# A change to a kernel

A Trainium2 kernel in Tile for eight cores. Each change is traced through the code before it is run; then its result is given, and at the end why.

## The inputs

From the reference program:

~~~python
kernel_name = 'mk_conv_preact_d1_conv_nchw256_988218'
_drawn_inputs = setup_float32
def setup_float32(seed: int = 0):
    np.random.seed(seed)
    _w = jnp.asarray
    def _rec_inputs():
        import jax
        import jax.numpy as jnp
        _gk = jax.random.key(0)
        x = -0.000125 + 0.9999 * jax.random.normal(jax.random.fold_in(_gk, 1), (8, 256, 128, 128), jnp.float32)
        return x
    x = _rec_inputs()
    def _L0_conv_setup():
        import jax, jax.numpy as jnp
        import numpy as np
        B, C, H, W = (8, 256, 128, 128)
        HEADS = 16
        HEADC = C // HEADS
        EPS = 1e-05
        def _layernorm(x, w, b):
            mean = jnp.mean(x, axis=-1, keepdims=True)
            std = jnp.std(x, axis=-1, keepdims=True, ddof=1)
            return (x - mean) / (std + EPS) * w + b
        key = jax.random.key(0)
        k1, k2 = jax.random.split(key)
        x = jax.random.normal(k1, (B, C, H, W), dtype=jnp.float32)
        w_qkv = jax.random.normal(k2, (3 * C, C), dtype=jnp.float32) * (1.0 / np.sqrt(C))
        b_qkv = jnp.zeros((3 * C,), dtype=jnp.float32)
        kln_w = jnp.ones((HEADS, HEADC), dtype=jnp.float32)
        kln_b = jnp.zeros((HEADS, HEADC), dtype=jnp.float32)
        vln_w = jnp.ones((HEADS, HEADC), dtype=jnp.float32)
        vln_b = jnp.zeros((HEADS, HEADC), dtype=jnp.float32)
        return {'x': x, 'w_qkv': w_qkv, 'b_qkv': b_qkv, 'kln_w': kln_w, 'kln_b': kln_b, 'vln_w': vln_w, 'vln_b': vln_b}
    _L0_conv_all = _L0_conv_setup()
    _L0_conv_in = {k: v for k, v in _L0_conv_all.items() if k in ('w_qkv', 'b_qkv', 'kln_w', 'kln_b', 'vln_w', 'vln_b', )}
    del _L0_conv_all
    return {
        "x": x,
        "L0_conv_w_qkv": _L0_conv_in["w_qkv"],
        "L0_conv_b_qkv": _L0_conv_in["b_qkv"],
        "L0_conv_kln_w": _L0_conv_in["kln_w"],
        "L0_conv_kln_b": _L0_conv_in["kln_b"],
        "L0_conv_vln_w": _L0_conv_in["vln_w"],
        "L0_conv_vln_b": _L0_conv_in["vln_b"],
    }
def setup_float32(seed=0):
    import zlib
    import numpy as np
    out = dict(_drawn_inputs(seed))
    spreads = {'L0_conv_b_qkv': (0.0, 0.1),
     'L0_conv_kln_w': (1.0, 0.2),
     'L0_conv_kln_b': (0.0, 0.1),
     'L0_conv_vln_w': (1.0, 0.2),
     'L0_conv_vln_b': (0.0, 0.1)}
    factors = {}
    for name, (base, spread) in spreads.items():
        noise = np.random.default_rng([zlib.crc32(name.encode()), seed]).standard_normal(out[name].shape)
        drawn = base * np.exp(spread * noise) if base else spread * noise
        out[name] = jnp.asarray(drawn.astype(out[name].dtype))
    for name, factor in factors.items():
        out[name] = (out[name] * factor).astype(out[name].dtype)
    return out
def setup_inputs():
    return {k: jnp.asarray(v).astype(jnp.bfloat16) for k, v in setup_float32(0).items()}
~~~

## The kernel

This version passes the check below.

~~~python
import ml_dtypes
import numpy as np
import concourse.bass as bass
from concourse import libnrt, mybir
from concourse.libnrt import get_dma_mask_from_physical
BF = mybir.dt.bfloat16
F32 = mybir.dt.float32
AF = mybir.ActivationFunctionType
ALU = mybir.AluOpType
AX = mybir.AxisListType
ET = mybir.EngineType
B, C, HW = 8, 256, 16384
NCORE = 8
TOK = HW // NCORE
HEADS, D = 16, 16
NS = 8
CT = 512
FREE_INC = 2
NX = 3
LAG = 7
NG = 2
GN_EPS, LN_EPS = 1e-5, 1e-5
def input_shard_spec():
    return {"x": (None, None, ("core_a", "core_b", "hbm"), None)}
def _constants():
    p = np.arange(128)
    dh_d, dh_h = p // 8, p % 8
    ho_h, ho_o = p // 16, p % 16
    same = (dh_h[:, None] == dh_h[None, :]).astype(np.float32)
    rm = np.zeros((16, 16), np.float32)
    rm[:15, :15] = np.eye(15)
    rm[15, :15] = -1
    b = {}
    for side, base in (("q", 0), ("k", 16), ("v", 32)):
        m = np.zeros((3, 128, 128), np.float32)
        for row in range(384):
            h, w = row // 48, row % 48 - base
            if 0 <= w < 16:
                for d in range(16):
                    center = 0.0 if side == "q" else 1 / 16
                    m[row // 128, row % 128, d * 8 + h] = (d == w) - center
        b["P" + side] = m.transpose(1, 0, 2).reshape(128, 384)
    b["mask"] = same
    b["ident"] = np.eye(128, dtype=np.float32)
    esel = (dh_d[:, None] == np.arange(16)[None, :]).astype(np.float32)
    b["esel"] = esel
    eselT = np.zeros((128, 128), np.float32)
    eselT[:16] = esel.T
    b["eselT"] = eselT
    ones2 = np.zeros((128, 128), np.float32)
    ones2[:2] = 1
    b["ones2"] = ones2
    par = np.zeros((128, 2, 128), np.float32)
    for a in range(2):
        for j in range(128):
            par[8 * a + dh_h[j], a, j] = 1
    b["parsel"] = par.reshape(128, 256)
    f = {}
    f["dmask"] = esel
    f["rc"] = same * rm[dh_d][:, dh_d]
    f["rb"] = same * (dh_d[None, :] == 15)
    hsame = (ho_h[:, None] == dh_h[None, :]).astype(np.float32)
    f["rmnat"] = hsame * rm[ho_o][:, dh_d]
    f["e15nat"] = hsame * (dh_d[None, :] == 15)
    f["ident32"] = np.eye(128, dtype=np.float32)
    g = (p[:, None] // 8 == np.arange(16)[None, :]).astype(np.float32)
    f["gm"] = g / (8 * NCORE)
    gT = np.zeros((128, 128), np.float32)
    gT[:16] = g.T
    f["gmT"] = gT
    sel = np.zeros((128, 2), np.float32)
    sel[0, 0] = sel[1, 1] = 1
    f["rowsel"] = sel
    def pack(t):
        at, off = {}, 0
        for n, v in t.items():
            at[n] = (off, off + v.shape[1])
            off += v.shape[1]
        return at, np.concatenate(list(t.values()), axis=1)
    return pack(b), pack(f)
def kernel(tc, ins, outs):
    nc = tc.nc
    out = outs[0]
    x_in, w_in = ins["x"], ins["L0_conv_w_qkv"]
    b_in = ins["L0_conv_b_qkv"]
    V, A, T, G, S = nc.vector, nc.scalar, nc.tensor, nc.gpsimd, nc.sync
    (bat, btab), (fat, ftab) = _constants()
    bdram = nc.inline_tensor(btab.astype(ml_dtypes.bfloat16), name="ctab_b")
    fdram = nc.inline_tensor(ftab.astype(np.float32), name="ctab_f")
    with (
        tc.sbuf_pool(name="main", bufs=1) as mp,
        tc.sbuf_pool(name="work", bufs=2) as wp,
        tc.psum_pool(name="kvps", bufs=2) as kvpp,
        tc.psum_pool(name="gps", bufs=1) as gpp,
        tc.psum_pool(name="ops", bufs=2) as opp,
        tc.psum_pool(name="sps", bufs=1) as spp,
    ):
        xt = [mp.tile([128, 2, TOK], BF, name=f"x{b}") for b in range(B)]
        xn = [mp.tile([128, 2, TOK], BF, name=f"xn{i}") for i in range(NX)]
        NY = 2
        yb = [mp.tile([128, 16, 128], BF, name=f"y{i}") for i in range(NY)]
        slot = [mp.tile([128, 7, CT], BF, name=f"slot{i}") for i in range(NS)]
        gr = [mp.tile([16, 8, 256], BF, name=f"gr{i}") for i in range(NG)]
        gnr = [mp.tile([16, 8, 4], F32, name=f"gnr{i}") for i in range(B)]
        ctb = mp.tile([128, btab.shape[1]], BF, name="ctb")
        ctf = mp.tile([128, ftab.shape[1]], F32, name="ctf")
        wnat = mp.tile([128, 6, 256], BF, name="wnat")
        WT = mp.tile([128, 2, 512], BF, name="WT")
        Wq2 = mp.tile([128, 2, 256], BF, name="Wq2")
        bq2 = mp.tile([128, 2], BF, name="bq2")
        BvT = mp.tile([128, 2, 128], BF, name="BvT")
        biasm = mp.tile([128, 512], BF, name="biasm")
        lnw = mp.tile([16, 4, 16], BF, name="lnw")
        bnat = mp.tile([16, 48], BF, name="bnat")
        vnat = mp.tile([128, 2, 2], BF, name="vnat")
        brow = mp.tile([2, 768], BF, name="brow")
        tok = mp.tile([16, 1], F32, name="tok")
        gneps = mp.tile([16, 1], F32, name="gneps")
        act0 = mp.tile([16, 1], F32, name="act0")
        cb = lambda n: ctb[:, bat[n][0] : bat[n][1]]
        cf = lambda n: ctf[:, fat[n][0] : fat[n][1]]
        pid = S.partition_id()
        xsrc = [x_in[b].rearrange("(a p) h w -> p a (h w)", p=128) for b in range(B)]
        for a in range(2):
            S.dma_start(out=xt[0][:, a, :], in_=xsrc[0][:, a, :])
        A.dma_start(out=wnat[:], in_=w_in[:, :].rearrange("(t p) c -> p t c", p=128))
        A.dma_start(out=ctb[:], in_=bdram[:, :])
        A.dma_start(out=ctf[:], in_=fdram[:, :])
        with nc.allow_non_contiguous_dma(reason="small parameter vectors"):
            for i, n in enumerate(("kln_w", "kln_b")):
                A.dma_start(out=lnw[:, i, :], in_=ins["L0_conv_" + n][:, :])
            A.dma_start(out=bnat[:], in_=b_in[:].rearrange("(h w) -> h w", w=48))
            for i, n in enumerate(("vln_w", "vln_b")):
                A.dma_start(
                    out=vnat[:, :, i],
                    in_=ins["L0_conv_" + n][:, :].rearrange("(a h) o -> (h o) a", a=2),
                )
            A.dma_start(out=brow[:], in_=b_in[:].rearrange("(o n) -> o n", o=1).broadcast_to([2, 768]))
        for b in range(1, B):
            S.dma_start(out=xt[b][:], in_=xsrc[b])
        V.memset(gneps[:], GN_EPS)
        V.memset(tok[:], 0.0)
        A.activation(out=act0[:], in_=gneps[:], func=AF.Sqrt)
        V.memset(biasm[:], 0.0)
        def small(shape, name, dt=F32):
            return spp.tile(shape, dt, name=name, tag="s")
        stS, st2, stb = {}, {}, {}
        def gn_stats(b):
            s6 = wp.tile([128, 2, 4, 6], F32, name="s6")
            mv = wp.tile([128, 2, 2], F32, name="mv")
            for a in range(2):
                for q in range(4):
                    V.bn_stats(out=s6[:, a, q, :], in_=xt[b][:, a, q * 512 : (q + 1) * 512])
                    if q < 3:
                        yield
                V.bn_aggr(out=mv[:, a, :], in_=s6[:, a, :, :])
                if a == 0:
                    yield
            e2 = wp.tile([128, 2, 1], F32, name="e2")
            V.tensor_tensor(out=e2[:], in0=mv[:, :, 0:1], in1=mv[:, :, 0:1], op=ALU.mult)
            V.tensor_tensor(out=mv[:, :, 1:2], in0=mv[:, :, 1:2], in1=e2[:], op=ALU.add)
            yield
            ps = small([16, 4], "psgn")
            T.matmul(ps[:], lhsT=cf("gm"), rhs=mv[:].rearrange("p a s -> p (a s)"), start=True, stop=True)
            yield
            s = wp.tile([16, 4], F32, name="gns")
            V.tensor_copy(out=s[:], in_=ps[:])
            inc = cc.remote_dma_broadcast_einops(gnr[b][:], s[:], remote_sem=cc.sems[b], repeat="R p f -> S p R f")
            cc.wait_inc(cc.sems[b], inc, acquire=[gnr[b][:]])
        def gn_finish(b):
            r = wp.tile([16, 4], F32, name="gnred")
            V.tensor_reduce(out=r[:], in_=gnr[b][:].rearrange("p r f -> p f r"), axis=AX.X, op=ALU.add)
            rv = r[:].rearrange("p (a s) -> p a s", s=2)
            m2 = wp.tile([16, 2, 1], F32, name="gnm2")
            V.tensor_tensor(out=m2[:], in0=rv[:, :, 0:1], in1=rv[:, :, 0:1], op=ALU.mult)
            V.tensor_tensor(out=m2[:], in0=rv[:, :, 1:2], in1=m2[:], op=ALU.subtract)
            st = wp.tile([16, 2, 2], F32, name="gnst")
            A.activation(out=m2[:], in_=m2[:], func=AF.Sqrt, bias=gneps[:])
            if b:
                yield
            V.reciprocal(out=st[:, :, 0:1], in_=m2[:])
            V.scalar_tensor_tensor(
                out=st[:, :, 1:2], in0=rv[:, :, 0:1], scalar=-1.0, in1=st[:, :, 0:1], op0=ALU.mult, op1=ALU.mult
            )
            if b:
                yield
            ps = small([128, 4], "psst")
            T.matmul(ps[:], lhsT=cf("gmT")[0:16, :], rhs=st[:].rearrange("p a s -> p (a s)"), start=True, stop=True)
            if b:
                yield
            sb = wp.tile([128, 2, 2], F32, name="stb")
            V.tensor_copy(out=sb[:].rearrange("p a s -> p (a s)"), in_=ps[:])
            n = 4 if b == 0 else 1
            w = TOK // n
            for q in range(n):
                for a in range(2):
                    V.tensor_scalar(
                        out=xn[b % NX][:, a, q * w : (q + 1) * w],
                        in0=xt[b][:, a, q * w : (q + 1) * w],
                        scalar1=sb[:, a, 0:1],
                        scalar2=sb[:, a, 1:2],
                        op0=ALU.mult,
                        op1=ALU.add,
                    )
                    yield
        def setup_kv_weights():
            for ct in range(2):
                ps = small([128, 2, 2, 128], "psw")
                for si, side in enumerate("kv"):
                    for a in range(2):
                        for rt in range(3):
                            T.matmul(
                                ps[:, si, a, :],
                                lhsT=wnat[:, a * 3 + rt, ct * 128 : (ct + 1) * 128],
                                rhs=cb("P" + side)[:, rt * 128 : (rt + 1) * 128],
                                start=rt == 0,
                                stop=rt == 2,
                            )
                A.activation(out=WT[:, ct, :], in_=ps[:].rearrange("p s a j -> p (s a j)"), func=AF.Copy)
            bc = wp.tile([2, 512], F32, name="bc", bufs=1)
            bs = wp.tile([2, 16], F32, name="bs", bufs=1)
            hi = wp.tile([2, 512], BF, name="bhi", bufs=1)
            lo = wp.tile([2, 512], F32, name="blo", bufs=1)
            bview = brow[:].rearrange("p (h w) -> p h w", w=48)
            for si in range(2):
                src = bview[:, :, 16 * (si + 1) : 16 * (si + 2)]
                V.tensor_reduce(out=bs[:], in_=src, axis=AX.X, op=ALU.add)
                V.tensor_scalar(out=bs[:], in0=bs[:], scalar1=1 / 16, scalar2=None, op0=ALU.mult)
                for a in range(2):
                    V.tensor_tensor(
                        out=bc[:, si * 256 + a * 128 : si * 256 + (a + 1) * 128].rearrange("p (d h) -> p h d", h=8),
                        in0=src[:, a * 8 : (a + 1) * 8, :],
                        in1=bs[:, a * 8 : (a + 1) * 8].rearrange("p (h o) -> p h o", o=1).broadcast_to([2, 8, 16]),
                        op=ALU.subtract,
                    )
            V.tensor_copy(out=hi[:], in_=bc[:])
            V.tensor_tensor(out=lo[:], in0=bc[:], in1=hi[:], op=ALU.subtract)
            V.tensor_scalar(out=lo[:], in0=lo[:], scalar1=cf("rowsel")[0:2, 1:2], scalar2=None, op0=ALU.mult)
            V.scalar_tensor_tensor(
                out=biasm[0:2, :], in0=hi[:], scalar=cf("rowsel")[0:2, 0:1], in1=lo[:], op0=ALU.mult, op1=ALU.add
            )
        def setup_out_weights():
            for a in range(2):
                ps = small([128, 48], "pspar")
                T.matmul(
                    ps[:, 0:32],
                    lhsT=cb("parsel")[0:16, a * 128 : (a + 1) * 128],
                    rhs=lnw[:, 0:2, :].rearrange("p i d -> p (i d)"),
                    start=True,
                    stop=True,
                )
                T.matmul(
                    ps[:, 32:48],
                    lhsT=cb("parsel")[0:16, a * 128 : (a + 1) * 128],
                    rhs=bnat[:, 0:16],
                    start=True,
                    stop=True,
                )
                pm = wp.tile([128, 3, 16], F32, name="pm")
                V.tensor_tensor(
                    out=pm[:],
                    in0=ps[:].rearrange("p (i d) -> p i d", d=16),
                    in1=cf("dmask").rearrange("p (i d) -> p i d", i=1).broadcast_to([128, 3, 16]),
                    op=ALU.mult,
                )
                pc = wp.tile([128, 3], F32, name="pc")
                V.tensor_reduce(out=pc[:], in_=pm[:], axis=AX.X, op=ALU.add)
                ps2 = small([128, 256], "pswq")
                for rt in range(3):
                    T.matmul(
                        ps2[:],
                        lhsT=cb("Pq")[:, rt * 128 : (rt + 1) * 128],
                        rhs=wnat[:, a * 3 + rt, :],
                        start=rt == 0,
                        stop=rt == 2,
                    )
                uv = wp.tile([128, 2, 257], F32, name="uv", bufs=1)
                wq = wp.tile([128, 257], F32, name="wqp", bufs=1)
                V.tensor_scalar(out=wq[:, 0:256], in0=ps2[:], scalar1=1 / HW, scalar2=None, op0=ALU.mult)
                V.tensor_scalar(out=wq[:, 256:257], in0=pc[:, 2:3], scalar1=1 / HW, scalar2=None, op0=ALU.mult)
                for i in range(2):
                    V.tensor_scalar(out=uv[:, i, :], in0=wq[:], scalar1=pc[:, i : i + 1], scalar2=None, op0=ALU.mult)
                ps3 = small([128, 257], "pswq2")
                T.matmul(ps3[:], lhsT=cf("rc"), rhs=uv[:, 0, :], start=True, stop=False)
                T.matmul(ps3[:], lhsT=cf("rb"), rhs=uv[:, 1, :], start=False, stop=True)
                V.tensor_copy(out=Wq2[:, a, :], in_=ps3[:, 0:256])
                V.tensor_copy(out=bq2[:, a : a + 1], in_=ps3[:, 256:257])
                xv = wp.tile([128, 128], F32, name="xv", bufs=1)
                vf = wp.tile([128, 2], F32, name="vf", bufs=1)
                V.tensor_copy(out=vf[:], in_=vnat[:, a, :])
                V.tensor_scalar(out=xv[:], in0=cf("rmnat"), scalar1=vf[:, 0:1], scalar2=None, op0=ALU.mult)
                V.scalar_tensor_tensor(
                    out=xv[:], in0=cf("e15nat"), scalar=vf[:, 1:2], in1=xv[:], op0=ALU.mult, op1=ALU.add
                )
                ps4 = small([128, 128], "psbv")
                T.matmul(ps4[:], lhsT=xv[:], rhs=cf("ident32"), start=True, stop=True)
                V.tensor_copy(out=BvT[:, a, :], in_=ps4[:])
        gtile = {}
        ysq = {}
        def kv_project(j, pr):
            b, g = j // 4, j % 4
            if pr == 0:
                ysq[j] = (yb[j % NY], wp.tile([128, 16, 128], BF, name="sq"))
            y, sq = ysq[j]
            ps = kvpp.tile([128, 2, 512], F32, name="kv")
            for t in range(2):
                at = g * 512 + pr * 256 + t * 128
                T.matmul(ps[:, t, :], lhsT=cb("ones2"), rhs=biasm[:], start=True, stop=False)
                for ct in range(2):
                    T.matmul(
                        ps[:, t, :],
                        lhsT=xn[b % NX][:, ct, at : at + 128],
                        rhs=WT[:, ct, :],
                        start=False,
                        stop=ct == 1,
                    )
            A.activation(
                out=sq[:, pr * 8 : pr * 8 + 8, :],
                in_=ps[:].rearrange("p t (s j) -> p (t s) j", j=128),
                func=AF.Square,
            )
            A.activation(
                out=y[:, pr * 8 : pr * 8 + 8, 0:120],
                in_=ps[:].rearrange("p t (s j) -> p (t s) j", j=128)[:, :, 0:120],
                func=AF.Copy,
            )
        sdev = {}
        def kv_sum(j):
            sq = ysq[j][1]
            t1 = wp.tile([128, 16, 64], BF, name="t1", bufs=1)
            V.tensor_tensor(out=t1[:], in0=sq[:, :, 0:64], in1=sq[:, :, 64:128], op=ALU.add)
            t2 = wp.tile([128, 16, 32], BF, name="t2", bufs=1)
            V.tensor_tensor(out=t2[:], in0=t1[:, :, 0:32], in1=t1[:, :, 32:64], op=ALU.add)
            t3 = wp.tile([128, 16, 16], BF, name="t3", bufs=1)
            V.tensor_tensor(out=t3[:], in0=t2[:, :, 0:16], in1=t2[:, :, 16:32], op=ALU.add)
            ss = wp.tile([128, 16, 8], F32, name="ss")
            V.tensor_tensor(out=ss[:], in0=t3[:, :, 0:8], in1=t3[:, :, 8:16], op=ALU.add)
            sd = wp.tile([128, 16, 8], F32, name="sd")
            A.activation(out=sd[:], in_=ss[:], func=AF.Sqrt, scale=1 / 15)
            sdev[j] = sd
        def kv_scale(j):
            y, sd = ysq[j][0], sdev[j]
            V.tensor_scalar(out=y[:, :, 120:128], in0=sd[:], scalar1=LN_EPS, scalar2=None, op0=ALU.add)
            yv = y[:].rearrange("p (t s a) j -> p t s a j", s=2, a=2)
            pr = wp.tile([128, 4, 2, 8], F32, name="pr")
            rp = wp.tile([128, 4, 2, 8], BF, name="rp")
            V.tensor_tensor(out=pr[:], in0=yv[:, :, 0, :, 120:128], in1=yv[:, :, 1, :, 120:128], op=ALU.mult)
            with nc.allow_low_precision(reason="bf16 operand of the scaling"):
                V.reciprocal(out=rp[:], in_=pr[:])
            for a in range(2):
                ka = y[:].rearrange("p (t s a) (d h) -> p t s a d h", s=2, a=2, h=8)[:, :, 0, a]
                V.tensor_tensor(
                    out=ka,
                    in0=ka,
                    in1=rp[:, :, a, :].rearrange("p t (o h) -> p t o h", o=1).broadcast_to([128, 4, 16, 8]),
                    op=ALU.mult,
                )
        def kv_gram(j):
            b, g, y = j // 4, j % 4, ysq[j][0]
            if g == 0:
                gtile[b] = gpp.tile([128, 2, 128], F32, name="gacc")
            for t in range(4):
                for a in range(2):
                    first = g == 0 and t == 0 and a == 0
                    last = g == 3 and t == 3
                    T.matmul(
                        gtile[b][:, a, :],
                        lhsT=y[:, t * 4 + 2 + a, :],
                        rhs=y[:, t * 4 + a, :],
                        start=first,
                        stop=last,
                        skip_group_check=True,
                    )
        amat = {}
        def g_chain(b):
            mask2 = cb("mask").rearrange("p (o j) -> p o j", o=1).broadcast_to([128, 2, 128])
            gm = wp.tile([128, 2, 128], BF, name="gmk")
            V.tensor_tensor(out=gm[:], in0=gtile[b][:], in1=mask2, op=ALU.mult)
            yield
            ps = small([16, 256], "psge")
            T.matmul(ps[:], lhsT=cb("esel"), rhs=gm[:].rearrange("p a j -> p (a j)"), start=True, stop=True)
            s = wp.tile([16, 256], BF, name="gs")
            A.activation(out=s[:], in_=ps[:], func=AF.Copy)
            r = gr[b % NG]
            inc = cc.remote_dma_broadcast_einops(r[:], s[:], remote_sem=cc.sems[8 + b], repeat="R p f -> S p R f")
            cc.wait_inc(cc.sems[8 + b], inc, acquire=[r[:]])
            yield
            ps = small([128, 256], "psgr")
            for k in range(8):
                T.matmul(ps[:], lhsT=cb("eselT")[0:16, :], rhs=r[:, k, :], start=k == 0, stop=k == 7)
            gf = wp.tile([128, 2, 128], BF, name="gf")
            V.tensor_tensor(out=gf[:], in0=ps[:].rearrange("p (a j) -> p a j", a=2), in1=mask2, op=ALU.mult)
            yield
            ps2 = small([128, 2, 128], "psm")
            for a in range(2):
                T.matmul(ps2[:, a, :], lhsT=gf[:, a, :], rhs=BvT[:, a, :], start=True, stop=True)
            mm = wp.tile([128, 2, 128], BF, name="mm")
            V.tensor_copy(out=mm[:], in_=ps2[:])
            yield
            ps3 = small([128, 2, 2, 128], "psa")
            for a in range(2):
                for ct in range(2):
                    T.matmul(
                        ps3[:, ct, a, :],
                        lhsT=Wq2[:, a, ct * 128 : (ct + 1) * 128],
                        rhs=mm[:, a, :],
                        start=True,
                        stop=True,
                    )
            at = wp.tile([128, 2, 256], BF, name="at")
            A.activation(out=at[:], in_=ps3[:].rearrange("p c a o -> p c (a o)"), func=AF.Copy)
            yield
            ps4 = small([128, 2], "psc")
            for a in range(2):
                T.matmul(ps4[:, a : a + 1], lhsT=mm[:, a, :], rhs=bq2[:, a : a + 1], start=True, stop=True)
            co = wp.tile([128, 2], F32, name="co")
            V.tensor_copy(out=co[:], in_=ps4[:])
            amat[b] = (at, co)
        def out_tile(k):
            b, q = k // 8, k % 8
            a, s0 = q // 4, q % 4 * CT
            at, co = amat[b]
            ps = opp.tile([128, CT], F32, name="po")
            for ct in range(2):
                T.matmul(
                    ps[:],
                    lhsT=at[:, ct, a * 128 : (a + 1) * 128],
                    rhs=xn[b % NX][:, ct, s0 : s0 + CT],
                    start=ct == 0,
                    stop=ct == 1 and k % 2 == 0,
                )
            dst = xt[b][:, a, s0 : s0 + CT]
            if k % 2 == 0:
                V.scalar_tensor_tensor(
                    out=dst, in0=ps[:], scalar=co[:, a : a + 1], in1=dst, op0=ALU.add, op1=ALU.add
                )
            else:
                T.matmul(ps[:], lhsT=cb("ident"), rhs=dst, start=False, stop=True)
                A.activation(out=dst, in_=ps[:], func=AF.Identity, bias=co[:, a : a + 1], scale=1.0)
        stores = []
        def send_chunk(k):
            b, q = k // 8, k % 8
            a, t = q // 4, q % 4
            s = k % NS
            arrive = cc.sems[16 + s]
            free = cc.sems[16 + NS + s]
            src = xt[b][:, a, t * CT : (t + 1) * CT]
            dst = slot[s]
            phys = libnrt.logical_to_physical_core_id
            for arm in tc.SwitchCoreId([ET.Pool], n=128):
                r = arm.logical % 8
                root = phys(arm.logical - r)
                if r == 0:
                    masks = [get_dma_mask_from_physical(phys(arm.logical + i), root) for i in range(1, 8)]
                    if k >= NS:
                        cc.remote_sem_update_broadcast(free, release=[dst[:]])
                        cc.wait_inc(free, FREE_INC, acquire_for_writing=[tok[:]])
                    else:
                        cc.wait_entry_barrier(synchronizes=[])
                    cc.wait_inc(arrive, sum(m.bit_count() for m in masks), acquire=[dst[:]])
                else:
                    if k >= NS:
                        cc.wait_inc(free, FREE_INC, block_collective=True)
                    cc.remote_dma(
                        dst[:, r - 1, :],
                        src,
                        remote_sem=arrive,
                        pid=root % 8,
                        routing_id=arm.pa.rid,
                        dma_engine_mask=get_dma_mask_from_physical(arm.pa.phys, root),
                    )
            orow = out[b, a * 128 : (a + 1) * 128].rearrange("c (r t h) w -> c r t (h w)", r=8, t=4)
            one = S.dma_start(out=orow[:, 0, t, :], in_=src, cond=(pid == 0))
            if k >= 2:
                tc.add_manual_dep(
                    one.ins,
                    stores[k - 2],
                    mybir.DependencyInfo(mybir.DependencyClass.Sync, mybir.DependencyReason.DATA),
                    reason="two chunks in the queue",
                )
            two = S.dma_start(out=orow[:, 1:8, t, :], in_=dst[:], cond=(pid == 0))
            stores.append(two.ins.name)
        shared = [t[:] for t in (*slot, *gr, *gnr)]
        with (
            tc.manual_schedule(engines={ET.PE, ET.Activation, ET.DVE, ET.Pool, ET.SP}),
            tc.collective(replica_groups=[list(range(8))], shared_outs=shared, sems=16 + 2 * NS) as cc,
        ):
            def run(*gens):
                for gen in gens:
                    for _ in gen:
                        pass
            run(gn_stats(0))
            setup_kv_weights()
            run(gn_finish(0))
            N = 4 * B
            stats, chain, finish = None, None, None
            def adv(gen, n=1):
                for _ in range(n):
                    if gen is not None:
                        next(gen, None)
            stats = gn_stats(1)
            for j in range(N + LAG):
                b, g = j // 4, j % 4
                k = j - LAG
                if j == 1:
                    setup_out_weights()
                if g == 0 and 0 < b and b + 1 < B:
                    stats = gn_stats(b + 1)
                if g == 2 and b + 1 < B:
                    run(stats)
                    finish = gn_finish(b + 1)
                if k >= 0:
                    out_tile(2 * k)
                if j < N:
                    kv_project(j, 0)
                if 0 < j <= N:
                    kv_sum(j - 1)
                if g == 2:
                    adv(chain)
                if g in (0, 1):
                    adv(stats, 2)
                if j < N:
                    kv_project(j, 1)
                if 0 < j <= N:
                    kv_scale(j - 1)
                if g == 2:
                    adv(chain)
                if k >= 0:
                    out_tile(2 * k + 1)
                if 0 < j <= N:
                    kv_gram(j - 1)
                if g == 0 and 0 < b <= B:
                    chain = g_chain(b - 1)
                    adv(chain, 2)
                elif g == 2:
                    adv(chain, 2)
                if g in (0, 1):
                    adv(stats, 2)
                if g in (2, 3):
                    adv(finish, 3)
                    if g == 3 and finish is not None:
                        run(finish)
                if k >= 0:
                    send_chunk(2 * k)
                    send_chunk(2 * k + 1)
~~~

## The check

Each version is built for the chip and then run in the instruction-level simulator with its race detector on. The run must end, and the outputs must be finite and agree with the reference within bounds. A version can fail by a data race, a semaphore race, a deadlock, NaN or inf, wrong values, a read of memory that it has not written, or a refusal by the build. The simulator fills memory that was never written with NaN and refuses most reads of bytes that still belong to an earlier tile. Tile gives a tile its slot at its first write; tiles of one tag take their slots in the order in which the code first writes them, while other ready work may be reordered; a deadlock over slots is found when the kernel is built.

## Change 1, to the kernel above

~~~diff
--- before.py
+++ after.py
@@ -63,11 +63,7 @@
     f["rmnat"] = hsame * rm[ho_o][:, dh_d]
     f["e15nat"] = hsame * (dh_d[None, :] == 15)
     f["ident32"] = np.eye(128, dtype=np.float32)
-    g = (p[:, None] // 8 == np.arange(16)[None, :]).astype(np.float32)
-    f["gm"] = g / (8 * NCORE)
-    gT = np.zeros((128, 128), np.float32)
-    gT[:16] = g.T
-    f["gmT"] = gT
+    f["gm"] = (p[:, None] // 8 == p[None, :] // 8) / (8.0 * NCORE)
     sel = np.zeros((128, 2), np.float32)
     sel[0, 0] = sel[1, 1] = 1
     f["rowsel"] = sel
@@ -97,11 +93,11 @@
     ):
         xt = [mp.tile([128, 2, TOK], BF, name=f"x{b}") for b in range(B)]
         xn = [mp.tile([128, 2, TOK], BF, name=f"xn{i}") for i in range(NX)]
-        NY = 2
+        NY = 3
         yb = [mp.tile([128, 16, 128], BF, name=f"y{i}") for i in range(NY)]
         slot = [mp.tile([128, 7, CT], BF, name=f"slot{i}") for i in range(NS)]
         gr = [mp.tile([16, 8, 256], BF, name=f"gr{i}") for i in range(NG)]
-        gnr = [mp.tile([16, 8, 4], F32, name=f"gnr{i}") for i in range(B)]
+        gnr = [mp.tile([128, 8, 4], F32, name=f"gnr{i}") for i in range(B)]
         ctb = mp.tile([128, btab.shape[1]], BF, name="ctb")
         ctf = mp.tile([128, ftab.shape[1]], F32, name="ctf")
         wnat = mp.tile([128, 6, 256], BF, name="wnat")
@@ -115,8 +111,8 @@
         vnat = mp.tile([128, 2, 2], BF, name="vnat")
         brow = mp.tile([2, 768], BF, name="brow")
         tok = mp.tile([16, 1], F32, name="tok")
-        gneps = mp.tile([16, 1], F32, name="gneps")
-        act0 = mp.tile([16, 1], F32, name="act0")
+        gneps = mp.tile([128, 1], F32, name="gneps")
+        act0 = mp.tile([128, 1], F32, name="act0")
         cb = lambda n: ctb[:, bat[n][0] : bat[n][1]]
         cf = lambda n: ctf[:, fat[n][0] : fat[n][1]]
         pid = S.partition_id()
@@ -159,37 +155,29 @@
             e2 = wp.tile([128, 2, 1], F32, name="e2")
             V.tensor_tensor(out=e2[:], in0=mv[:, :, 0:1], in1=mv[:, :, 0:1], op=ALU.mult)
             V.tensor_tensor(out=mv[:, :, 1:2], in0=mv[:, :, 1:2], in1=e2[:], op=ALU.add)
-            yield
-            ps = small([16, 4], "psgn")
-            T.matmul(ps[:], lhsT=cf("gm"), rhs=mv[:].rearrange("p a s -> p (a s)"), start=True, stop=True)
-            yield
-            s = wp.tile([16, 4], F32, name="gns")
-            V.tensor_copy(out=s[:], in_=ps[:])
-            inc = cc.remote_dma_broadcast_einops(gnr[b][:], s[:], remote_sem=cc.sems[b], repeat="R p f -> S p R f")
+            inc = cc.remote_dma_broadcast_einops(
+                gnr[b][:], mv[:].rearrange("p a s -> p (a s)"), remote_sem=cc.sems[b], repeat="R p f -> S p R f"
+            )
             cc.wait_inc(cc.sems[b], inc, acquire=[gnr[b][:]])
         def gn_finish(b):
-            r = wp.tile([16, 4], F32, name="gnred")
+            r = wp.tile([128, 4], F32, name="gnred")
             V.tensor_reduce(out=r[:], in_=gnr[b][:].rearrange("p r f -> p f r"), axis=AX.X, op=ALU.add)
-            rv = r[:].rearrange("p (a s) -> p a s", s=2)
-            m2 = wp.tile([16, 2, 1], F32, name="gnm2")
-            V.tensor_tensor(out=m2[:], in0=rv[:, :, 0:1], in1=rv[:, :, 0:1], op=ALU.mult)
-            V.tensor_tensor(out=m2[:], in0=rv[:, :, 1:2], in1=m2[:], op=ALU.subtract)
-            st = wp.tile([16, 2, 2], F32, name="gnst")
+            yield
+            ps = small([128, 4], "psst")
+            T.matmul(ps[:], lhsT=cf("gm"), rhs=r[:], start=True, stop=True)
+            g = wp.tile([128, 2, 2], F32, name="gng")
+            V.tensor_copy(out=g[:], in_=ps[:].rearrange("p (a s) -> p a s", s=2))
+            m2 = wp.tile([128, 2, 1], F32, name="gnm2")
+            V.tensor_tensor(out=m2[:], in0=g[:, :, 0:1], in1=g[:, :, 0:1], op=ALU.mult)
+            V.tensor_tensor(out=m2[:], in0=g[:, :, 1:2], in1=m2[:], op=ALU.subtract)
+            V.tensor_scalar(out=m2[:], in0=m2[:], scalar1=0.0, scalar2=None, op0=ALU.max)
             A.activation(out=m2[:], in_=m2[:], func=AF.Sqrt, bias=gneps[:])
-            if b:
-                yield
-            V.reciprocal(out=st[:, :, 0:1], in_=m2[:])
+            yield
+            sb = wp.tile([128, 2, 2], F32, name="stb")
+            V.reciprocal(out=sb[:, :, 0:1], in_=m2[:])
             V.scalar_tensor_tensor(
-                out=st[:, :, 1:2], in0=rv[:, :, 0:1], scalar=-1.0, in1=st[:, :, 0:1], op0=ALU.mult, op1=ALU.mult
+                out=sb[:, :, 1:2], in0=g[:, :, 0:1], scalar=-1.0, in1=sb[:, :, 0:1], op0=ALU.mult, op1=ALU.mult
             )
-            if b:
-                yield
-            ps = small([128, 4], "psst")
-            T.matmul(ps[:], lhsT=cf("gmT")[0:16, :], rhs=st[:].rearrange("p a s -> p (a s)"), start=True, stop=True)
-            if b:
-                yield
-            sb = wp.tile([128, 2, 2], F32, name="stb")
-            V.tensor_copy(out=sb[:].rearrange("p a s -> p (a s)"), in_=ps[:])
             n = 4 if b == 0 else 1
             w = TOK // n
             for q in range(n):
@@ -217,10 +205,10 @@
                                 stop=rt == 2,
                             )
                 A.activation(out=WT[:, ct, :], in_=ps[:].rearrange("p s a j -> p (s a j)"), func=AF.Copy)
-            bc = wp.tile([2, 512], F32, name="bc", bufs=1)
+            bc = scratch[0:2, 0:512]
             bs = wp.tile([2, 16], F32, name="bs", bufs=1)
             hi = wp.tile([2, 512], BF, name="bhi", bufs=1)
-            lo = wp.tile([2, 512], F32, name="blo", bufs=1)
+            lo = scratch[0:2, 512:1024]
             bview = brow[:].rearrange("p (h w) -> p h w", w=48)
             for si in range(2):
                 src = bview[:, :, 16 * (si + 1) : 16 * (si + 2)]
@@ -233,12 +221,13 @@
                         in1=bs[:, a * 8 : (a + 1) * 8].rearrange("p (h o) -> p h o", o=1).broadcast_to([2, 8, 16]),
                         op=ALU.subtract,
                     )
-            V.tensor_copy(out=hi[:], in_=bc[:])
-            V.tensor_tensor(out=lo[:], in0=bc[:], in1=hi[:], op=ALU.subtract)
-            V.tensor_scalar(out=lo[:], in0=lo[:], scalar1=cf("rowsel")[0:2, 1:2], scalar2=None, op0=ALU.mult)
+            V.tensor_copy(out=hi[:], in_=bc)
+            V.tensor_tensor(out=lo, in0=bc, in1=hi[:], op=ALU.subtract)
+            V.tensor_scalar(out=lo, in0=lo, scalar1=cf("rowsel")[0:2, 1:2], scalar2=None, op0=ALU.mult)
             V.scalar_tensor_tensor(
-                out=biasm[0:2, :], in0=hi[:], scalar=cf("rowsel")[0:2, 0:1], in1=lo[:], op0=ALU.mult, op1=ALU.add
+                out=biasm[0:2, :], in0=hi[:], scalar=cf("rowsel")[0:2, 0:1], in1=lo, op0=ALU.mult, op1=ALU.add
             )
+        scratch = xn[2][:].rearrange("p a t -> p (a t)").bitcast(F32)
         def setup_out_weights():
             for a in range(2):
                 ps = small([128, 48], "pspar")
@@ -274,26 +263,26 @@
                         start=rt == 0,
                         stop=rt == 2,
                     )
-                uv = wp.tile([128, 2, 257], F32, name="uv", bufs=1)
-                wq = wp.tile([128, 257], F32, name="wqp", bufs=1)
+                uv = scratch[:, 0:514].rearrange("p (i c) -> p i c", i=2)
+                wq = scratch[:, 520:777]
                 V.tensor_scalar(out=wq[:, 0:256], in0=ps2[:], scalar1=1 / HW, scalar2=None, op0=ALU.mult)
                 V.tensor_scalar(out=wq[:, 256:257], in0=pc[:, 2:3], scalar1=1 / HW, scalar2=None, op0=ALU.mult)
                 for i in range(2):
-                    V.tensor_scalar(out=uv[:, i, :], in0=wq[:], scalar1=pc[:, i : i + 1], scalar2=None, op0=ALU.mult)
+                    V.tensor_scalar(out=uv[:, i, :], in0=wq, scalar1=pc[:, i : i + 1], scalar2=None, op0=ALU.mult)
                 ps3 = small([128, 257], "pswq2")
                 T.matmul(ps3[:], lhsT=cf("rc"), rhs=uv[:, 0, :], start=True, stop=False)
                 T.matmul(ps3[:], lhsT=cf("rb"), rhs=uv[:, 1, :], start=False, stop=True)
                 V.tensor_copy(out=Wq2[:, a, :], in_=ps3[:, 0:256])
                 V.tensor_copy(out=bq2[:, a : a + 1], in_=ps3[:, 256:257])
-                xv = wp.tile([128, 128], F32, name="xv", bufs=1)
+                xv = scratch[:, 784:912]
                 vf = wp.tile([128, 2], F32, name="vf", bufs=1)
                 V.tensor_copy(out=vf[:], in_=vnat[:, a, :])
-                V.tensor_scalar(out=xv[:], in0=cf("rmnat"), scalar1=vf[:, 0:1], scalar2=None, op0=ALU.mult)
+                V.tensor_scalar(out=xv, in0=cf("rmnat"), scalar1=vf[:, 0:1], scalar2=None, op0=ALU.mult)
                 V.scalar_tensor_tensor(
-                    out=xv[:], in0=cf("e15nat"), scalar=vf[:, 1:2], in1=xv[:], op0=ALU.mult, op1=ALU.add
+                    out=xv, in0=cf("e15nat"), scalar=vf[:, 1:2], in1=xv, op0=ALU.mult, op1=ALU.add
                 )
                 ps4 = small([128, 128], "psbv")
-                T.matmul(ps4[:], lhsT=xv[:], rhs=cf("ident32"), start=True, stop=True)
+                T.matmul(ps4[:], lhsT=xv, rhs=cf("ident32"), start=True, stop=True)
                 V.tensor_copy(out=BvT[:, a, :], in_=ps4[:])
         gtile = {}
         ysq = {}
@@ -489,57 +478,66 @@
                 for gen in gens:
                     for _ in gen:
                         pass
+            N = 4 * B
+            events = {}
+            def at(j, p, gen, n=1):
+                events.setdefault((j, p), []).append((gen, n))
+            def ev(j, p):
+                for gen, n in events.get((j, p), ()):
+                    for _ in range(n):
+                        next(gen, None)
             run(gn_stats(0))
             setup_kv_weights()
             run(gn_finish(0))
-            N = 4 * B
-            stats, chain, finish = None, None, None
-            def adv(gen, n=1):
-                for _ in range(n):
-                    if gen is not None:
-                        next(gen, None)
-            stats = gn_stats(1)
-            for j in range(N + LAG):
-                b, g = j // 4, j % 4
-                k = j - LAG
+            for b in range(B):
+                J = 4 * b
+                ch = g_chain(b)
+                at(J + 4, 3, ch)
+                at(J + 5, 0, ch)
+                for p in ((5, 2), (5, 3), (6, 0), (6, 0)) if b == 0 else ((6, 0), (6, 1), (6, 2), (6, 3)):
+                    at(J + p[0], p[1], ch)
+                if b + 1 < B:
+                    st = gn_stats(b + 1)
+                    if b == 0:
+                        plan = [(0, 1, 2), (0, 2, 2), (0, 3, 2), (1, 0, 2), (1, 1, 1)]
+                    else:
+                        plan = [(-1, 1, 1), (-1, 2, 1), (-1, 3, 1), (0, 1, 1), (0, 2, 1), (0, 3, 1)]
+                        plan += [(1, 0, 1), (1, 1, 1), (1, 2, 1)]
+                    for dj, p, n in plan:
+                        at(J + dj, p, st, n)
+                    fin = gn_finish(b + 1)
+                    for dj, p in ((2, 3), (3, 0), (3, 1), (3, 2), (3, 3)):
+                        at(J + dj, p, fin)
+            nxt = 0
+            def emit_out(j):
+                nonlocal nxt
+                if nxt < 8 * B and j >= nxt // 8 * 4 + (6 if nxt < 8 else LAG):
+                    out_tile(nxt)
+                    nxt += 1
+                    return [nxt - 1]
+                return []
+            j = 0
+            while nxt < 8 * B:
                 if j == 1:
                     setup_out_weights()
-                if g == 0 and 0 < b and b + 1 < B:
-                    stats = gn_stats(b + 1)
-                if g == 2 and b + 1 < B:
-                    run(stats)
-                    finish = gn_finish(b + 1)
-                if k >= 0:
-                    out_tile(2 * k)
                 if j < N:
                     kv_project(j, 0)
                 if 0 < j <= N:
                     kv_sum(j - 1)
-                if g == 2:
-                    adv(chain)
-                if g in (0, 1):
-                    adv(stats, 2)
+                if 2 <= j < N + 2 and j % 4 != 1:
+                    kv_gram(j - 2)
+                ev(j, 0)
+                made = emit_out(j)
+                ev(j, 1)
                 if j < N:
                     kv_project(j, 1)
                 if 0 < j <= N:
                     kv_scale(j - 1)
-                if g == 2:
-                    adv(chain)
-                if k >= 0:
-                    out_tile(2 * k + 1)
-                if 0 < j <= N:
+                ev(j, 2)
+                made += emit_out(j)
+                if j % 4 == 0 and 0 < j <= N:
                     kv_gram(j - 1)
-                if g == 0 and 0 < b <= B:
-                    chain = g_chain(b - 1)
-                    adv(chain, 2)
-                elif g == 2:
-                    adv(chain, 2)
-                if g in (0, 1):
-                    adv(stats, 2)
-                if g in (2, 3):
-                    adv(finish, 3)
-                    if g == 3 and finish is not None:
-                        run(finish)
-                if k >= 0:
-                    send_chunk(2 * k)
-                    send_chunk(2 * k + 1)
+                ev(j, 3)
+                for k in made:
+                    send_chunk(k)
+                j += 1
~~~

### Trace

1. Hunks in order.
 - Table: `gm` becomes [128,128], built as a bool array / 64.0; `gmT` goes.
 - `NY` 2→3; `gnr`, `gneps`, `act0` go from 16 to 128 partitions.
 - `gn_stats`: no `psgn` matmul; `mv` itself is broadcast into `gnr[b]` on `cc.sems[b]`.
 - `gn_finish`: reduce, one matmul into tag "s", copy to `gng`, a max with 0, Sqrt, `stb` computed directly; yields moved.
 - `bc`, `lo`, `uv`, `wq`, `xv` become F32 views of `xn[2]`.
 - Driver: an event table `(j, p)`, `emit_out`, `kv_gram` delayed, loop until `nxt` = 64.

2. Group statistics. `gm[p, j]` is 1/64 where p//8 == j//8, so the matmul sums 8 channels, and the reduce sums 8 cores: 64 per-core means, divided by 64. The table is concatenated, possibly as float64, then `ftab.astype(np.float32)`. Column 1 of `mv` is var + mean², so g holds E[x] and E[x²]; m2 = E[x²] − E[x]². Then Sqrt with `gneps[:]` [128,1], reciprocal, and −mean·rstd. This matches the old algebra; the broadcast back through `gmT` is now inside `gm`. No other printed line uses `gmT`. `gneps` is memset over its whole [128,1] before `act0` and the first finish. Values agree.

3. Broadcast shape. The source `mv[:].rearrange("p a s -> p (a s)")` is [128,4] and `gnr[b]` is [128,8,4], fitting `"R p f -> S p R f"`. Both columns of `mv` are written on every partition before the send: `bn_aggr` for a=0,1, then the in-place add. Could `mv` be overwritten in flight? It has two slots; stats(2) takes stats(0)'s slot, and the source read is an access of the tile like that of the former `gns`. Each `gnr[b]` is used once, so no peer can overwrite a live one. How the helper builds descriptors is left out; nothing printed limits it to 16 partitions, and `remote_dma` of chunks already spans 128.

4. Scratch ranges. `xn[2]` holds 2·2048 bf16, which is 2048 F32. `bc` 0:512 and `lo` 512:1024; later `uv` 0:514, `wq` 520:777, `xv` 784:912. The simultaneously live ranges are disjoint. All F32 operands meet F32 table entries in the matmuls (`rc`, `rb`, `ident32`). `bc` is filled by si, a = 4 pieces of 128 before `hi` reads it; `uv[:, i, :]` is filled to 257 because `wq` 0:256 and 256:257 are written. `scratch` is bound before either closure is called.

5. When does `xn[2]` become real data? `gn_finish(2)` belongs to b=1, J=4: events (6,3),(7,0),(7,1),(7,2),(7,3). Setup runs before the loop and at j=1. The views are of the same tile, so the write at (7,1) comes after the reads in program order and is tracked as an access of that tile. For a=1, `uv` is rewritten after PE read it for a=0, again a tracked WAR on the same bytes. DVE read-after-write uses Tile's semaphores as with ordinary tiles. The two SBUF inputs of `lo` and `bc` operations start at partition 0, so the quadrant hazard does not arise.

6. Generator counts. `gn_stats` has 3 yields at a=0, one after aggr, 3 at a=1: 8 nexts. For b=0 the plan gives 2+2+2+2 by (1,0), and a harmless ninth. For b=1: (3,1),(3,2),(3,3),(4,1),(4,2),(4,3),(5,0),(5,1) is eight. Finish starts at (J+2,3), later. `gn_finish(b≥1)`: reduce; matmul to Sqrt; reciprocal plus a=0; a=1; end: five nexts, five events. a=1 of `xn` is written at (J+3,2), before `kv_project(J+4,0)`. `gn_finish(0)` is run out whole.

7. Chain: six segments, six events. For b=0: (4,3),(5,0),(5,2),(5,3),(6,0),(6,0); `amat[0]` exists before `emit_out(6)`, which follows `ev(j,0)`. For b=1: (8,3),(9,0),(10,0..3); first out of b=1 has threshold 4+7 = 11. For b=7: (32,3),(33,0),(34,0..3); out from 35. The loop is still running there as `nxt` < 64.

8. Outputs. b=0: tiles 0,1 at j=6 to 6,7 at j=9; `nxt`=8 waits at j=10 and starts at 11; then 8 tiles per 4 trips, tile 63 at j=38. `made` lists each k once, ascending, so slots k%8, `stores[k-2]` and the free/arrive sequence are unchanged. Parity k%2 in `out_tile` is independent of the call position.

9. Is `xn` overwritten too early? `gn_finish(3)` writes `xn[0]` at (11,1); outputs of b=0 end at j=9. `gn_finish(4)` writes `xn[1]` at (15,1); outputs of b=1 end at j=14. `gn_finish(7)` writes `xn[1]` at (27,1); outputs of b=4 run 23..26. Closed.

10. Gram order. j=2: gram(0); 3: gram(1); 4: gram(2), then after `kv_scale(3)` gram(3); 5: none; 6: gram(4); 32: gram(30), gram(31). All 32 are covered in order, so `first` and `last` stay at the ends of a group. gram(m) needs `kv_scale(m)` at trip m+1: gram(2) at j=4 has it from j=3, gram(3) comes after `kv_scale(3)` in the same trip. `yb` has three buffers: y of m is refilled at m+3, gram(m) comes by m+2. With two it would have been late; `NY = 3` closes this. `gacc` has one slot: chain(0) reads at (4,3), gram(4) first writes at j=6.

11. PSUM and slots. Banks: kv 4, gacc 1, po 2, "s" 1 (psa is exactly 2048 bytes): 8. With one "s" slot, does any holder span a yield? `psst` is written and copied in one segment, and each chain tile also. `at`/`co` have two slots: at(2) is written at (14,2), and at(0)'s last use is at j=9; at(3) at (18,2), at(1)'s last at 14. No slot cycle. SBUF: +4096 for `yb`, −7692 for the removed scratch tiles; no pressure.

12. Cross-core reuse of `gr[b%2]`. Chain 2 sends into `gr[0]` at (13,0). A peer reads `gr[0]` of chain 0 on PE at (5,2), before its own chain 1 `psge` matmul at (9,0), whose result feeds the `gs` copy and send. The sender has waited on `sems[9]` from all cores at (9,0). The Trainium skill says matmuls start and complete in program order, and the ACT copy follows through a semaphore. For b≥1 step three is (J+6,0), still before (J+9,0). The chain is causal.

13. Pool order. Every core runs chain send, stats send and chunks in the same sequence: (5,0) chain 0, (5,1) stats 2, j=6 chunks 0,1. Root waits on chunk k only need peers at the same position; peers' `free` wait needs chunk k−8, whose store is already in SP's queue. No circular wait found.

14. Names. The driver's `at` is shadowed locally in `kv_project`, `g_chain` and `out_tile`, each of which assigns it before use. `nonlocal nxt` binds to `kernel`, where `nxt = 0` is assigned. Closed.

15. Weighing. No fault was met. The riskiest new access is the F32 view over `xn[2]`; its last reader is `setup_out_weights()` at j=1, and (7,1) is the first normalised write. Residual doubt is the 128-partition statistics broadcast, whose builder is unseen. The forecast is that the version passes.

Verdict before the run: it passes the check (chance of passing: 84 in 100).

### Result

The version passed the check.

## Why change 1 passed

A near version deadlocked:

~~~text
concourse.bass_interp.DeadlockException: Deadlock detected!
Tile psm_632 (needed by I-633, InstMatmult from kernel.py::398) is waiting for a slot of tag 's' of pool 'sps' (bufs=1); all of that tag's slots are held by psgn_630.
If the tiles on a line above must be live at the same time, raise bufs= for their tag or give some of them another tag.
Core 0, ins I-634, InstMatmult from kernel.py::398 deadlocked waiting for instruction I-633, InstMatmult from kernel.py::398 to start in instruction I-634
Core 0, ins I-636, InstTensorCopy from kernel.py::400 deadlocked waiting for instruction I-634, InstMatmult from kernel.py::398 to complete in instruction I-636
[cut]
~~~

From that version to this one (the hunks that bear on the fault; 3 others are left out):

~~~diff
--- before.py
+++ after.py
@@ -160,36 +156,27 @@
             V.tensor_tensor(out=e2[:], in0=mv[:, :, 0:1], in1=mv[:, :, 0:1], op=ALU.mult)
             V.tensor_tensor(out=mv[:, :, 1:2], in0=mv[:, :, 1:2], in1=e2[:], op=ALU.add)
-            yield
-            ps = small([16, 4], "psgn")
-            T.matmul(ps[:], lhsT=cf("gm"), rhs=mv[:].rearrange("p a s -> p (a s)"), start=True, stop=True)
-            yield
-            s = wp.tile([16, 4], F32, name="gns")
-            V.tensor_copy(out=s[:], in_=ps[:])
-            inc = cc.remote_dma_broadcast_einops(gnr[b][:], s[:], remote_sem=cc.sems[b], repeat="R p f -> S p R f")
+            inc = cc.remote_dma_broadcast_einops(
+                gnr[b][:], mv[:].rearrange("p a s -> p (a s)"), remote_sem=cc.sems[b], repeat="R p f -> S p R f"
+            )
             cc.wait_inc(cc.sems[b], inc, acquire=[gnr[b][:]])
         def gn_finish(b):
-            r = wp.tile([16, 4], F32, name="gnred")
+            r = wp.tile([128, 4], F32, name="gnred")
             V.tensor_reduce(out=r[:], in_=gnr[b][:].rearrange("p r f -> p f r"), axis=AX.X, op=ALU.add)
-            rv = r[:].rearrange("p (a s) -> p a s", s=2)
-            m2 = wp.tile([16, 2, 1], F32, name="gnm2")
-            V.tensor_tensor(out=m2[:], in0=rv[:, :, 0:1], in1=rv[:, :, 0:1], op=ALU.mult)
-            V.tensor_tensor(out=m2[:], in0=rv[:, :, 1:2], in1=m2[:], op=ALU.subtract)
+            yield
+            ps = small([128, 4], "psst")
+            T.matmul(ps[:], lhsT=cf("gm"), rhs=r[:], start=True, stop=True)
+            g = wp.tile([128, 2, 2], F32, name="gng")
+            V.tensor_copy(out=g[:], in_=ps[:].rearrange("p (a s) -> p a s", s=2))
+            m2 = wp.tile([128, 2, 1], F32, name="gnm2")
+            V.tensor_tensor(out=m2[:], in0=g[:, :, 0:1], in1=g[:, :, 0:1], op=ALU.mult)
+            V.tensor_tensor(out=m2[:], in0=g[:, :, 1:2], in1=m2[:], op=ALU.subtract)
             V.tensor_scalar(out=m2[:], in0=m2[:], scalar1=0.0, scalar2=None, op0=ALU.max)
-            st = wp.tile([16, 2, 2], F32, name="gnst")
             A.activation(out=m2[:], in_=m2[:], func=AF.Sqrt, bias=gneps[:])
-            if b:
-                yield
-            V.reciprocal(out=st[:, :, 0:1], in_=m2[:])
+            yield
+            sb = wp.tile([128, 2, 2], F32, name="stb")
+            V.reciprocal(out=sb[:, :, 0:1], in_=m2[:])
             V.scalar_tensor_tensor(
-                out=st[:, :, 1:2], in0=rv[:, :, 0:1], scalar=-1.0, in1=st[:, :, 0:1], op0=ALU.mult, op1=ALU.mult
+                out=sb[:, :, 1:2], in0=g[:, :, 0:1], scalar=-1.0, in1=sb[:, :, 0:1], op0=ALU.mult, op1=ALU.mult
             )
-            if b:
-                yield
-            ps = small([128, 4], "psst")
-            T.matmul(ps[:], lhsT=cf("gmT")[0:16, :], rhs=st[:].rearrange("p a s -> p (a s)"), start=True, stop=True)
-            if b:
-                yield
-            sb = wp.tile([128, 2, 2], F32, name="stb")
-            V.tensor_copy(out=sb[:].rearrange("p a s -> p (a s)"), in_=ps[:])
             n = 4 if b == 0 else 1
             w = TOK // n
@@ -513,13 +500,13 @@
                     st = gn_stats(b + 1)
                     if b == 0:
-                        plan = [(0, 1, 2), (0, 2, 2), (0, 3, 2), (1, 0, 2), (1, 1, 1), (1, 2, 1), (1, 3, 1)]
+                        plan = [(0, 1, 2), (0, 2, 2), (0, 3, 2), (1, 0, 2), (1, 1, 1)]
                     else:
                         plan = [(-1, 1, 1), (-1, 2, 1), (-1, 3, 1), (0, 1, 1), (0, 2, 1), (0, 3, 1)]
-                        plan += [(1, 0, 1), (1, 1, 1), (1, 2, 1), (1, 3, 1), (2, 0, 1)]
+                        plan += [(1, 0, 1), (1, 1, 1), (1, 2, 1)]
                     for dj, p, n in plan:
                         at(J + dj, p, st, n)
                     fin = gn_finish(b + 1)
-                    for p, n in ((0, 1), (1, 2), (2, 1), (3, 2)):
-                        at(J + 3, p, fin, n)
+                    for dj, p in ((2, 3), (3, 0), (3, 1), (3, 2), (3, 3)):
+                        at(J + dj, p, fin)
             nxt = 0
             def emit_out(j):
~~~

The tightest place is tag "s" of pool `sps`: one slot, shared by statistics, chain and setup tiles. Under `tc.manual_schedule`, the copy that drains a tile must not come, on its engine, behind work that needs the next one.

In the near version `gn_stats` wrote `psgn`, met a `yield`, and only then did `V.tensor_copy(out=s[:], in_=ps[:])`. Its plan for b=1 (J=4) puts the ninth advance, the matmul, at (5,2) and the tenth, the copy, at (5,3). Chain 0 is registered earlier, and its fourth segment, which writes `psm`, also falls at (5,3), so it is emitted before the copy. `psm_632` therefore waits for the slot held by `psgn_630`. The copy that would free it is emitted later on the same engine, behind I-636, the copy of `psm` named as stuck. The rules are that the one slot stays held until its tile is drained, and that `tc.manual_schedule` makes each engine issue its instructions in the order written; the message names the holder and the waiter.

Here `gn_stats` sends `mv` itself and takes no "s" tile. In `gn_finish` the `psst` matmul is followed directly by `V.tensor_copy(out=g[:], in_=ps[:].rearrange("p (a s) -> p a s", s=2))`, with no `yield` between. Every chain tile is drained within its segment too.

The original kernel had the same `psgn` yield; there eight advances were followed by `run(stats)`, which emitted matmul and copy together.

On a chip. No chip run of this version is shown, and a pass in the simulator leaves that open.

The trace in hindsight. Step 11 decided it: it asked whether a holder of the one "s" slot spans a yield, and closed that with `psst` and the chain tiles drained in their own segments.

Step 12 is false in "has waited on `sems[9]` from all cores at (9,0)". This `cc.wait_inc`, without `block_collective=True`, only declares the count; the wait binds at this core's first read of `gr[1]`, the `psgr` matmuls of chain 1 at (10,0). The order still holds, since chain 2's `psge` matmul follows those `psgr` matmuls on PE, the `gs` copy waits for that matmul, and the send at (13,0) waits for the copy.

Step 3 rested on the unseen broadcast helper. The pass settles in the simulator the doubt about its 128-partition form, and the `xn[2]` scratch views.

To carry over. When generators that share a one-slot PSUM tag are rescheduled as events, check each matmul-to-copy span for a `yield`, and list in emission order what other tile of that tag is first written before the copy.
